# A change to a kernel

A Trainium2 kernel in Tile for eight cores. Each change is traced through the code before it is run; then its result is given, and at the end why.

## The inputs

From the reference program:

~~~python
kernel_name = 'mk_xattn_ffn_d1_seqx_r4_397407'
~~~

The reference program's inputs, by name, type and shape, before any split over the cores:

~~~text
x: bfloat16 [4, 512, 256]
ctx_1024: bfloat16 [4, 512, 256]
mask_BxS2_ff1: bfloat16 [4, 512]
L0_xattn_wq: bfloat16 [256, 256]
L0_xattn_wk: bfloat16 [256, 256]
L0_xattn_wv: bfloat16 [256, 256]
L0_xattn_ln_gamma: bfloat16 [256]
L0_xattn_ln_beta: bfloat16 [256]
L0_xattn_dense_w: bfloat16 [256, 256]
L0_xattn_dense_b: bfloat16 [256]
L0_ffn_gate_w: bfloat16 [8, 256]
L0_ffn_w1: bfloat16 [8, 1024, 256]
L0_ffn_w2: bfloat16 [8, 256, 1024]
~~~

## The kernel

This version passes the check below.

~~~python
import numpy as np
import ml_dtypes
from concourse import mybir, bass
AF = mybir.ActivationFunctionType
OP = mybir.AluOpType
BF = mybir.dt.bfloat16
F32 = mybir.dt.float32
ALL = [list(range(8))]
AX = mybir.AxisListType
CAP = 96
NU = CAP // 16
TH = CAP
TH0 = 64
def input_shard_spec():
    b = ("core_a", "core_b")
    return {
        "ctx_1024": (b, "hbm", None),
        "mask_BxS2_ff1": (b, "hbm"),
    }
def _consts():
    p = np.arange(128)
    blk = (p[:, None] // 16 == p[None, :] // 16).astype(np.float32)
    tri = (p[:, None] < p[None, :]).astype(np.float32)
    iota8 = np.broadcast_to(np.arange(8)[None, :], (128, 8))
    blkq = ((p[:, None] % 32) // 16 == np.arange(32)[None, :] // 16).astype(np.float32)
    iota_ce = np.broadcast_to(np.repeat(np.arange(1, CAP + 1), 8)[None, :], (128, 8 * CAP))
    iota_ce = np.where(iota_ce > TH, -1, iota_ce)
    a, g, m = p // 32, (p // 4) % 8, p % 4
    perm = np.zeros((128, 128))
    perm[p, g * 16 + a * 4 + m] = 1
    return np.concatenate([blkq, iota8, blk, tri, perm, iota_ce], axis=1).astype(ml_dtypes.bfloat16)
NC1 = 32 + 8 + 3 * 128
def kernel(tc, ins, outs):
    nc = tc.nc
    V, S, G, T, SP = nc.vector, nc.scalar, nc.gpsimd, nc.tensor, nc.sync
    x, ctx, msk = ins["x"], ins["ctx_1024"], ins["mask_BxS2_ff1"]
    wq, wk, wv = ins["L0_xattn_wq"], ins["L0_xattn_wk"], ins["L0_xattn_wv"]
    gam, bet = ins["L0_xattn_ln_gamma"], ins["L0_xattn_ln_beta"]
    dw, db = ins["L0_xattn_dense_w"], ins["L0_xattn_dense_b"]
    gw, w1, w2 = ins["L0_ffn_gate_w"], ins["L0_ffn_w1"], ins["L0_ffn_w2"]
    out = outs[0]
    cd = nc.inline_tensor(_consts(), name="ktable")
    S.preload_act_table_set("natural_log_exp_and_others")
    def rsqrt(out_ap, in_ap, eps, scale=1.0):
        S.activation(out=out_ap, in_=in_ap, func=AF.Ln, scale=scale, bias=eps)
        S.activation(out=out_ap, in_=out_ap, func=AF.Exp, scale=-0.5)
    with (
        tc.sbuf_pool(name="sb", bufs=1) as sb,
        tc.tile_pool(name="wk2", bufs=2) as wp,
        tc.psum_pool(name="ps", bufs=1) as ps,
        tc.manual_schedule(),
    ):
        def tp():
            return ps.tile([128, 1024], BF, name="tp", tag="tp", bufs=2)
        def mm():
            return ps.tile([128, 512], F32, name="mm", tag="mm", bufs=4)
        def sm():
            return ps.tile([128, 512], F32, name="sm", tag="sm", bufs=1)
        cst = sb.tile([128, NC1 + 8 * CAP], BF, name="cst")
        ones = sb.tile([128, 128], BF, name="ones")
        ident_t = sb.tile([128, 128], BF, name="ident")
        full0 = sb.tile([128, 1], BF, name="full0")
        pa = sb.tile([128, 128], BF, name="pa")
        pb = sb.tile([128, 128], BF, name="pb")
        warm = sb.tile([128, 512], BF, name="warm")
        ctx_s = sb.tile([128, 2, 256], BF, name="ctx_s")
        x_s = sb.tile([128, 2, 256], BF, name="x_s")
        x_r = sb.tile([128, 2, 256], BF, name="x_r")
        wk_s = sb.tile([128, 2, 256], BF, name="wk_s")
        wv_s = sb.tile([128, 2, 256], BF, name="wv_s")
        wq_s = sb.tile([128, 2, 256], BF, name="wq_s")
        dw_s = sb.tile([128, 2, 256], BF, name="dw_s")
        w1_s = sb.tile([128, 8, 256], BF, name="w1_s")
        w2_s = sb.tile([128, 2, 1024], BF, name="w2_s")
        gw_s = sb.tile([8, 256], BF, name="gw_s")
        msk_s = sb.tile([128, 2], BF, name="msk_s")
        gb = sb.tile([128, 2, 256], BF, name="gb")
        db_s = sb.tile([1, 256], BF, name="db_s")
        KVx = sb.tile([128, 4, 2, 128], BF, name="KVx")
        ident = ident_t[:]
        def keep_warm(n):
            p = ps.tile([128, 512], F32, name="wt", tag="wt", bufs=1)
            for _ in range(n):
                T.matmul(p[:], lhsT=warm[:, 0:128], rhs=warm[:], start=True, stop=True)
        pid = SP.partition_id()
        S.dma_start(out=ctx_s[:], in_=ctx[0, :, :].rearrange("(p j) d -> p j d", j=2))
        S.dma_start(out=wk_s[:], in_=wk[:, :].rearrange("(k p) n -> p k n", p=128))
        S.dma_start(out=wv_s[:], in_=wv[:, :].rearrange("(k p) n -> p k n", p=128))
        xv = x[:, :, :].flatten_outer_dims().rearrange("(s k c i) d -> s c k i d", s=2, k=8, c=8)
        for s_ in range(2):
            SP.dma_start(out=x_s[:, s_, :], in_=xv[s_, pid, :, :, :])
        SP.dma_start(out=wq_s[:], in_=wq[:, :].rearrange("(k p) n -> p k n", p=128))
        SP.dma_start(out=dw_s[:], in_=dw[:, :].rearrange("(k p) n -> p k n", p=128))
        SP.dma_start(out=gw_s[:], in_=gw[:, :])
        SP.dma_start(out=db_s[:], in_=db[:].unsqueeze(0))
        SP.dma_start(out=x_r[:], in_=x[:, :, :].flatten_outer_dims().rearrange("(t p c) d -> c p t d", t=2, c=8)[pid, :, :, :])
        SP.dma_start(out=w1_s[:], in_=w1[pid, :, :].rearrange("(t p) d -> p t d", p=128))
        SP.dma_start(out=w2_s[:], in_=w2[pid, :, :].rearrange("(t p) f -> p t f", p=128))
        V.memset(ones[:], 1.0)
        V.memset(warm[:], 0.0)
        V.memset(full0[:], TH / TH0)
        V.memset(pb[:], -1.0 / 256)
        G.affine_select(out=ident, in_=ones[:], pattern=[[-1, 128]], compare_op=OP.is_equal, fill=0.0, base=0, channel_multiplier=1)
        G.memset(KVx[:], 0.0)
        G.dma_start(out=msk_s[:], in_=msk[0, :].rearrange("(p j) -> p j", j=2))
        G.dma_start(out=gb[:, 0, :], in_=gam[:].partition_broadcast(128))
        G.dma_start(out=gb[:, 1, :], in_=bet[:].partition_broadcast(128))
        G.dma_start(out=cst[:, 0:NC1], in_=cd[:, 0:NC1])
        G.dma_start(out=cst[:, NC1:NC1 + 8 * CAP], in_=cd[:, NC1:NC1 + 8 * CAP])
        V.tensor_tensor(out=pa[:], in0=ident, in1=pb[:], op=OP.add)
        blkq = cst[:, 0:32]
        iota8 = cst[:, 32:40]
        blk = cst[:, 40:168]
        tri = cst[:, 168:296]
        perm = cst[:, 296:424]
        iota_ce = cst[:, NC1:NC1 + 8 * CAP]
        keep_warm(5)
        ctxT = sb.tile([128, 2, 256], BF, name="ctxT")
        for k in range(2):
            p = tp()
            for j in range(2):
                T.transpose(p[:, j * 128:(j + 1) * 128], ctx_s[:, j, k * 128:(k + 1) * 128], ident)
            (V.tensor_copy if k else S.copy)(out=ctxT[:, k, :], in_=p[:, 0:256])
        keep_warm(1)
        em = sb.tile([128, 2], F32, name="em")
        em2 = sb.tile([128, 2], F32, name="em2")
        kp = sb.tile([128, 2, 256], BF, name="kp")
        vv = sb.tile([128, 2, 2, 130], BF, name="vv")
        gq = sb.tile([128, 2, 2, 32], BF, name="gq")
        e2x = sb.tile([128, 2], F32, name="e2x")
        mx_x = sb.tile([128, 2], F32, name="mx_x")
        epx = sb.tile([128, 2], F32, name="epx")
        G.tensor_copy(out=em[:], in_=msk_s[:])
        G.tensor_tensor(out=em2[:], in0=em[:], in1=em[:], op=OP.mult)
        for j in range(2):
            G.tensor_copy(out=vv[:, j, :, 128:129], in_=em[:, j:j + 1].unsqueeze(1).broadcast_to([128, 2, 1]))
            G.tensor_copy(out=vv[:, j, :, 129:130], in_=em2[:, j:j + 1].unsqueeze(1).broadcast_to([128, 2, 1]))
        for q in range(4):
            r = slice(q * 32, (q + 1) * 32)
            G.tensor_tensor(
                out=gq[r, :, :, :].rearrange("p g i n -> p (g i) n"),
                in0=gb[r, :, :].rearrange("p g (i n) -> p (g i) n", i=2)[:, :, q * 32:(q + 1) * 32],
                in1=blkq[r, :].unsqueeze(1).broadcast_to([32, 4, 32]), op=OP.mult)
        xb = sb.tile([128, 2, 256], BF, name="xb")
        st = sb.tile([128, 2, 2, 6], F32, name="stk")
        mv = sb.tile([128, 2, 2, 2], F32, name="mvk")
        rr = sb.tile([128, 2, 2], F32, name="rrk")
        nm = sb.tile([128, 2, 2], F32, name="nmk")
        kts = [sb.tile([128, 256], BF, name=f"kt{j}") for j in range(2)]
        def project(w, j):
            p = mm()
            for k in range(2):
                T.matmul(p[:, 0:256], lhsT=ctxT[:, k, j * 128:(j + 1) * 128], rhs=(wk_s, wv_s)[w][:, k, :], start=(k == 0), stop=(k == 1))
            V.bn_stats(out=st[:, w, j, :], in_=p[:, 0:256])
            V.bn_aggr(out=mv[:, w, j, :], in_=st[:, w, j, :])
            return p
        w1T = sb.tile([128, 2, 1024], BF, name="w1T")
        w2T = sb.tile([128, 8, 256], BF, name="w2T")
        def w_transposes(n):
            p = ps.tile([128, 1024], BF, name="wt", tag="mm", bufs=4)
            for t in range(8):
                src = w1_s[:, t, n * 128:(n + 1) * 128] if n < 2 else w2_s[:, t % 2, ((n - 2) * 4 + t // 2) * 128:((n - 2) * 4 + t // 2 + 1) * 128]
                T.transpose(p[:, t * 128:(t + 1) * 128], src, ident)
            return p
        def w_evac(p, n, h, E):
            dst = (w1T[:, n, :] if n < 2 else w2T[:, (n - 2) * 4:(n - 1) * 4, :].rearrange("p t d -> p (t d)"))[:, h * 512:(h + 1) * 512]
            (S.copy if E is S else E.tensor_copy)(out=dst, in_=p[:, h * 512:(h + 1) * 512])
        gpf = sb.tile([128, 2, 2], F32, name="gpf")
        stq = sb.tile([128, 2, 6], F32, name="stq")
        mvq = sb.tile([128, 2, 2], F32, name="mvq")
        rsq = sb.tile([128, 2], F32, name="rsq")
        nmq = sb.tile([128, 2], F32, name="nmq")
        qn = [sb.tile([128, 256], BF, name=f"qn{t}") for t in range(2)]
        rd = sb.tile([128, 2], F32, name="rd")
        dwc = sb.tile([128, 2, 512], BF, name="dwc")
        dbc = sb.tile([1, 512], BF, name="dbc")
        gc = sb.tile([8, 256], BF, name="gc")
        rg = sb.tile([8, 1], F32, name="rg")
        rb = sb.tile([1, 1], F32, name="rb")
        gT = sb.tile([128, 2, 8], BF, name="gT")
        junk8 = sb.tile([8, 256], BF, name="junk8")
        xT = sb.tile([128, 2, 256], BF, name="xT")
        wq_c = sb.tile([128, 2, 256], BF, name="wq_c")
        pk = [project(0, j) for j in range(2)]
        px = tp()
        for k in range(2):
            for s_ in range(2):
                T.transpose(px[:, (k * 2 + s_) * 128:(k * 2 + s_ + 1) * 128], x_s[:, s_, k * 128:(k + 1) * 128], ident)
        for s_ in range(2):
            junk = wp.tile([128, 256], BF, name="junk")
            S.activation(out=junk[:], in_=x_s[:, s_, :], func=AF.Square, scale=1e-3 / 16, accum_out=e2x[:, s_:s_ + 1])
        pv = [project(1, j) for j in range(2)]
        rsqrt(rr[:, 0, :], mv[:, 0, :, 1], 1e-6)
        S.copy(out=xT[:].rearrange("p k t -> p (k t)"), in_=px[:, 0:512])
        wqp = ps.tile([128, 512], F32, name="wqp", tag="tp", bufs=2)
        for i in range(2):
            for k in range(2):
                T.matmul(wqp[:, i * 256:(i + 1) * 256], lhsT=(pa if i == k else pb)[:], rhs=wq_s[:, k, :], start=(k == 0), stop=(k == 1))
        V.scalar_tensor_tensor(out=nm[:, 0, :], in0=mv[:, 0, :, 0], scalar=-1.0, in1=rr[:, 0, :], op0=OP.mult, op1=OP.mult)
        S.activation(out=kts[0][:], in_=pk[0][:, 0:256], func=AF.Identity, scale=rr[:, 0, 0:1], bias=nm[:, 0, 0:1])
        V.tensor_scalar(out=kts[1][:], in0=pk[1][:, 0:256], scalar1=rr[:, 0, 1:2], scalar2=nm[:, 0, 1:2], op0=OP.mult, op1=OP.add)
        gps = ps.tile([128, 512], F32, name="gps", tag="wt", bufs=1)
        for s_ in range(2):
            for k in range(2):
                T.matmul(gps[:, 4 + s_:5 + s_], lhsT=xT[:, k, s_ * 128:(s_ + 1) * 128], rhs=pb[:, 0:1], start=(k == 0), stop=(k == 1))
        for g in range(2):
            for i in range(2):
                T.matmul(gps[:, g * 2 + i:g * 2 + i + 1], lhsT=gb[0:1, g, i * 128:(i + 1) * 128], rhs=ones[0:1, 0:1], start=True, stop=True)
        S.activation(out=rr[:, 1, :], in_=mv[:, 1, :, 1], func=AF.Ln, bias=1e-6)
        S.activation(out=mx_x[:], in_=gps[:, 4:6], func=AF.Copy, scale=1e-3)
        S.copy(out=gpf[:, 0, :], in_=gps[:, 0:2])
        S.activation(out=gpf[:, 1, :], in_=gps[:, 2:4], func=AF.Copy, bias=1e-6)
        S.activation(out=rr[:, 1, :], in_=rr[:, 1, :], func=AF.Exp, scale=-0.5)
        G.tensor_tensor(out=mx_x[:], in0=mx_x[:], in1=mx_x[:], op=OP.mult)
        G.tensor_tensor(out=epx[:], in0=e2x[:], in1=mx_x[:], op=OP.subtract)
        G.tensor_scalar(out=epx[:], in0=epx[:], scalar1=0.0, scalar2=1e-11, op0=OP.max, op1=OP.add)
        S.copy(out=wq_c[:].rearrange("p k t -> p (k t)"), in_=wqp[:])
        qps = [sm(), ps.tile([128, 512], F32, name="qps1", tag="tp", bufs=2)]
        for s_ in range(2):
            for k in range(2):
                T.matmul(qps[s_][:, 0:256], lhsT=xT[:, k, s_ * 128:(s_ + 1) * 128], rhs=wq_c[:, k, :], start=(k == 0), stop=(k == 1))
        V.tensor_tensor(out=kts[1][:], in0=kts[1][:], in1=gb[:, 0, :], op=OP.mult)
        V.tensor_tensor(out=kts[0][:], in0=kts[0][:], in1=gb[:, 0, :], op=OP.mult)
        V.tensor_tensor(out=rr[:, 1, :], in0=rr[:, 1, :], in1=em2[:], op=OP.mult)
        V.tensor_tensor(out=kts[0][:], in0=kts[0][:], in1=gb[:, 1, :], op=OP.add)
        V.scalar_tensor_tensor(out=nm[:, 1, :], in0=mv[:, 1, :, 0], scalar=-1.0, in1=rr[:, 1, :], op0=OP.mult, op1=OP.mult)
        V.tensor_tensor(out=kts[1][:], in0=kts[1][:], in1=gb[:, 1, :], op=OP.add)
        for j in range(2):
            V.tensor_scalar(out=kp[:, j, :], in0=kts[j][:], scalar1=0.0, scalar2=1e-6, op0=OP.max, op1=OP.add)
        for j in range(2):
            S.activation(out=vv[:, j, :, 0:128], in_=pv[j][:, 0:256].rearrange("p (i n) -> p i n", i=2), func=AF.Identity, scale=rr[:, 1, j:j + 1], bias=nm[:, 1, j:j + 1])
        for s_ in range(2):
            V.bn_stats(out=stq[:, s_, :], in_=qps[s_][:, 0:256])
        for s_ in range(2):
            V.bn_aggr(out=mvq[:, s_, :], in_=stq[:, s_, :])
        kvp = mm()
        for j in range(2):
            for i in range(2):
                T.matmul(kvp[:, i * 130:(i + 1) * 130], lhsT=kp[:, j, i * 128:(i + 1) * 128], rhs=vv[:, j, i, :], start=(j == 0 and i == 0), stop=(j == 1), skip_group_check=True)
        kvv = kvp[:, 0:260].rearrange("p (i n) -> p i n", i=2)
        kvt = sb.tile([128, 2, 32], F32, name="kvt")
        kvb = sb.tile([128, 2, 34], BF, name="kvb")
        for s_ in range(2):
            S.activation(out=rsq[:, s_:s_ + 1], in_=mvq[:, s_, 1:2], func=AF.Ln, bias=epx[:, s_:s_ + 1])
        S.activation(out=rsq[:], in_=rsq[:], func=AF.Exp, scale=-0.5)
        for q in range(4):
            r = slice(q * 32, (q + 1) * 32)
            V.tensor_tensor(out=kvt[r, :, :], in0=kvv[r, :, q * 32:(q + 1) * 32], in1=gq[r, 0, :, :], op=OP.mult)
        V.tensor_copy(out=kvb[:, :, 32:34], in_=kvv[:, :, 128:130])
        V.scalar_tensor_tensor(out=nmq[:], in0=mvq[:, :, 0], scalar=-1.0, in1=rsq[:], op0=OP.mult, op1=OP.mult)
        for i in range(2):
            V.scalar_tensor_tensor(out=kvb[:, i, 0:32], in0=gq[:, 1, i, :], scalar=kvv[:, i, 129:130], in1=kvt[:, i, :], op0=OP.mult, op1=OP.add)
        ekv = sb.tile([128, 8, 68], BF, name="ekv")
        with tc.collective(replica_groups=ALL, shared_outs=[ekv[:]], sems=1) as cc:
            cc.remote_dma_broadcast_einops(ekv[:], kvb[:].rearrange("p i n -> p (i n)"), remote_sem=cc.sems[0], repeat="R p f -> S p R f")
            cc.wait_inc(cc.sems[0], 16, acquire=[ekv[:]])
        S.activation(out=qn[0][:], in_=qps[0][:, 0:256], func=AF.Identity, scale=rsq[:, 0:1], bias=nmq[:, 0:1])
        V.tensor_scalar(out=qn[1][:], in0=qps[1][:, 0:256], scalar1=rsq[:, 1:2], scalar2=nmq[:, 1:2], op0=OP.mult, op1=OP.add)
        wt0 = w_transposes(0)
        w_evac(wt0, 0, 0, V)
        w_evac(wt0, 0, 1, V)
        pq = [tp(), tp()]
        for s_ in range(2):
            for i in range(2):
                T.transpose(pq[i][:, s_ * 128:(s_ + 1) * 128], qn[s_][:, i * 128:(i + 1) * 128], ident)
        zq = [sb.tile([128, 16, 4, 4], BF, name=f"zq{i}") for i in range(2)]
        q1 = sb.tile([128, 16, 4, 2, 4], BF, name="q1")
        for i in range(2):
            zo, zi = zq[i][:].rearrange("p a b m -> p b m a"), pq[i][:, 0:256].rearrange("p (b m a) -> p b m a", b=4, m=4)
            if i:
                V.tensor_scalar(out=zo, in0=zi, scalar1=gpf[:, 0, i:i + 1], scalar2=gpf[:, 1, i:i + 1], op0=OP.mult, op1=OP.add)
            else:
                S.activation(out=zo, in_=zi, func=AF.Identity, scale=gpf[:, 0, i:i + 1], bias=gpf[:, 1, i:i + 1])
        wt1 = w_transposes(1)
        wt2 = w_transposes(2)
        for i in (1, 0):
            V.tensor_scalar(out=q1[:].rearrange("p a b h m -> p h (a b) m")[:, i, :, :], in0=zq[i][:].rearrange("p a b m -> p (a b) m"), scalar1=1e-6, scalar2=None, op0=OP.max)
        ek = ekv[:].rearrange("p (b s) (i n) -> p b s i n", b=4, i=2)
        kss = sb.tile([128, 4, 2], F32, name="kss")
        qs = sb.tile([128, 16, 32], BF, name="qs")
        denp = [sm(), ps.tile([128, 512], F32, name="den1", tag="tp", bufs=2)]
        nump = mm()
        den = sb.tile([128, 512], F32, name="den")
        att = sb.tile([128, 512], BF, name="att")
        attr = sb.tile([128, 2, 16, 16], BF, name="attr")
        attT = sb.tile([128, 2, 2, 128], BF, name="attT")
        for k in range(2):
            junk = wp.tile([128, 256], BF, name="junk")
            S.activation(out=junk[:], in_=dw_s[:, k, :], func=AF.Copy, scale=1.0 / 256, accum_out=rd[:, k:k + 1])
        S.activation(out=junk8[:], in_=gw_s[:], func=AF.Copy, scale=1.0 / 256, accum_out=rg[:])
        S.activation(out=junk8[0:1, :], in_=db_s[:], func=AF.Copy, scale=1.0 / 256, accum_out=rb[:])
        V.tensor_tensor(out=kss[:], in0=ek[:, :, 0, :, 32], in1=ek[:, :, 1, :, 32], op=OP.add)
        for h in range(2):
            V.tensor_tensor(
                out=qs[:, h * 8:(h + 1) * 8, :].rearrange("p a (g m) -> p a g m", m=4),
                in0=q1[:, h * 8:(h + 1) * 8].rearrange("p a b h m -> p a (b h) m"),
                in1=kss[:].rearrange("p b h -> p (b h)").unsqueeze(1).unsqueeze(3).broadcast_to([128, 8, 8, 4]), op=OP.mult)
        for q in range(4):
            r = slice(q * 32, (q + 1) * 32)
            (G if q >= 2 else V).tensor_tensor(out=KVx[r, :, :, q * 32:(q + 1) * 32], in0=ek[r, :, 0, :, 0:32], in1=ek[r, :, 1, :, 0:32], op=OP.add)
        for k in range(2):
            G.tensor_scalar(out=dwc[:, k, 0:256], in0=dw_s[:, k, :], scalar1=rd[:, k:k + 1], scalar2=None, op0=OP.subtract)
        G.tensor_tensor(out=dwc[:, :, 256:512], in0=dwc[:, :, 0:256], in1=gb[:, 0, :].unsqueeze(1).broadcast_to([128, 2, 256]), op=OP.mult)
        G.tensor_tensor(out=xb[:], in0=x_r[:], in1=gb[:, 1, :].unsqueeze(1).broadcast_to([128, 2, 256]), op=OP.add)
        for h in range(2):
            T.matmul(denp[h][:, 0:256], lhsT=blk, rhs=qs[:, h * 8:(h + 1) * 8, :].rearrange("p a g -> p (a g)"), start=True, stop=True)
        V.tensor_scalar(out=dbc[:, 0:256], in0=db_s[:], scalar1=rb[:], scalar2=None, op0=OP.subtract)
        V.tensor_tensor(out=dbc[:, 256:512], in0=dbc[:, 0:256], in1=gb[0:1, 0, :], op=OP.mult)
        V.tensor_scalar(out=gc[:], in0=gw_s[:], scalar1=rg[:], scalar2=None, op0=OP.subtract)
        nv = nump[:].rearrange("p (a b h m) -> p a b h m", a=16, b=4, h=2)
        for b in range(4):
            for i in range(2):
                T.matmul(nv[:, :, b, i, :], lhsT=KVx[:, b, i, :], rhs=q1[:, :, b, i, :], start=True, stop=True)
        for h in range(2):
            S.activation(out=den[:, h * 256:(h + 1) * 256], in_=denp[h][:, 0:256], func=AF.Ln, bias=1e-6)
            S.activation(out=den[:, h * 256:(h + 1) * 256], in_=den[:, h * 256:(h + 1) * 256], func=AF.Exp, scale=-1.0)
        gTp = ps.tile([128, 1024], BF, name="gTp", tag="wt", bufs=1)
        for k in range(2):
            T.transpose(gTp[:, k * 8:(k + 1) * 8], gc[:, k * 128:(k + 1) * 128], ident[0:8, 0:8])
        S.copy(out=gT[:].rearrange("p k e -> p (k e)"), in_=gTp[:, 0:16])
        wt3 = w_transposes(3)
        keep_warm(2)
        w_evac(wt1, 1, 0, S)
        pt = [tp(), tp()]
        for h in range(2):
            V.tensor_tensor(out=att[:, h * 256:(h + 1) * 256], in0=nump[:, h * 256:(h + 1) * 256], in1=den[:, h * 256:(h + 1) * 256], op=OP.mult)
            V.transpose(out=attr[:, :, h * 8:(h + 1) * 8, :].rearrange("p h a e -> p a h e"), in_=att[:, h * 256:(h + 1) * 256])
        ops = [sm(), mm()]
        def attT_half(h):
            for j in range(2):
                T.transpose(pt[h][:, j * 128:(j + 1) * 128], attr[:, j, h * 8:(h + 1) * 8, :].rearrange("p a e -> p (a e)"), perm)
            (V.tensor_copy if h else S.copy)(
                out=attT[:, h, :, :].rearrange("p t (x l m) -> p l (t x) m", l=2, m=4),
                in_=pt[h][:, 0:256].rearrange("p (l x m) -> p l x m", l=2, m=4))
        attT_half(0)
        w_evac(wt1, 1, 1, S)
        w_evac(wt2, 2, 0, S)
        w_evac(wt2, 2, 1, S)
        T.matmul(ops[0][:], lhsT=attT[:, 0, 0, :], rhs=dwc[:, 0, :], start=True, stop=False)
        attT_half(1)
        T.matmul(ops[1][:], lhsT=attT[:, 0, 1, :], rhs=dwc[:, 0, :], start=True, stop=False)
        w_evac(wt3, 3, 0, V)
        for t in range(2):
            T.matmul(ops[t][:], lhsT=ones[0:1, :], rhs=dbc[:], start=False, stop=False)
        x2 = sb.tile([128, 2, 256], BF, name="x2")
        x2T = sb.tile([128, 2, 256], BF, name="x2T")
        lp = sm()
        so = sb.tile([128, 2], F32, name="so")
        p2 = [tp(), tp()]
        for t in range(2):
            T.matmul(ops[t][:], lhsT=attT[:, 1, t, :], rhs=dwc[:, 1, :], start=False, stop=True)
        so2 = sb.tile([128, 6], F32, name="so2")
        so3 = sb.tile([128, 2, 2], F32, name="so3")
        junk = wp.tile([128, 256], BF, name="junk")
        S.activation(out=junk[:], in_=ops[0][:, 0:256], func=AF.Square, scale=1.0 / 16, accum_out=so3[:, 0, 1:2])
        V.bn_stats(out=so2[:], in_=ops[1][:, 0:256])
        V.bn_aggr(out=so3[:, 1, :], in_=so2[:])
        w_evac(wt3, 3, 1, V)
        rsqrt(so[:], so3[:, :, 1], 1e-6)
        for t in range(2):
            V.scalar_tensor_tensor(out=x2[:, t, :], in0=ops[t][:, 256:512], scalar=so[:, t:t + 1], in1=xb[:, t, :], op0=OP.mult, op1=OP.add)
        keep_warm(6)
        for t in range(2):
            for k in range(2):
                T.transpose(p2[t][:, k * 128:(k + 1) * 128], x2[:, t, k * 128:(k + 1) * 128], ident)
            S.copy(out=x2T[:, :, t * 128:(t + 1) * 128], in_=p2[t][:, 0:256].rearrange("p (k n) -> p k n", k=2))
        for t in range(2):
            for k in range(2):
                T.matmul(lp[:, t * 8:(t + 1) * 8], lhsT=x2T[:, k, t * 128:(t + 1) * 128], rhs=gT[:, k, :], start=(k == 0), stop=(k == 1))
        xn3 = sb.tile([128, 2, 256], BF, name="xn3")
        rs3 = sb.tile([128, 2], F32, name="rs3")
        st3 = sb.tile([128, 2, 6], F32, name="st3")
        mv3 = sb.tile([128, 2, 2], F32, name="mv3")
        nm3 = sb.tile([128, 2], F32, name="nm3")
        for t in range(2):
            V.bn_stats(out=st3[:, t, :], in_=x2[:, t, :])
        for t in range(2):
            V.bn_aggr(out=mv3[:, t, :], in_=st3[:, t, :])
        rsqrt(rs3[:], mv3[:, :, 1], 1e-5)
        mx = sb.tile([128, 2, 8], F32, name="mx")
        lg = lp[:, 0:16].rearrange("p (t e) -> p t e", t=2)
        ix = sb.tile([128, 2, 8], mybir.dt.uint32, name="ix")
        ixf = sb.tile([128, 2, 2], F32, name="ixf")
        oh = sb.tile([128, 2, 2, 8], BF, name="oh")
        mask = sb.tile([128, 2, 8], BF, name="mask")
        pm = sb.tile([128, 2, 8], BF, name="pm")
        for t in range(2):
            V.max(out=mx[:, t, :], in_=lg[:, t, :])
        for t in range(2):
            V.max_index(out=ix[:, t, :], in_max=mx[:, t, :], in_values=lg[:, t, :])
        dl = sb.tile([128, 2], F32, name="dl")
        ee = sb.tile([128, 2], F32, name="ee")
        g1 = sb.tile([128, 2, 2], F32, name="g1")
        og = sb.tile([128, 2, 2, 8], BF, name="og")
        gte = sb.tile([128, 2, 8], BF, name="gte")
        G.tensor_tensor(out=dl[:], in0=mx[:, :, 1], in1=mx[:, :, 0], op=OP.subtract)
        V.tensor_copy(out=ixf[:], in_=ix[:, :, 0:2])
        V.scalar_tensor_tensor(out=nm3[:], in0=mv3[:, :, 0], scalar=-1.0, in1=rs3[:], op0=OP.mult, op1=OP.mult)
        for t in range(2):
            S.activation(out=ee[:, t:t + 1], in_=dl[:, t:t + 1], func=AF.Exp, scale=rs3[:, t:t + 1])
        for t in range(2):
            S.activation(out=xn3[:, t, :], in_=x2[:, t, :], func=AF.Identity, scale=rs3[:, t:t + 1], bias=nm3[:, t:t + 1])
        V.tensor_tensor(
            out=oh[:].rearrange("p t s e -> p (t s) e"), in0=iota8.unsqueeze(1).broadcast_to([128, 4, 8]),
            in1=ixf[:].rearrange("p t s -> p (t s)").unsqueeze(2).broadcast_to([128, 4, 8]), op=OP.is_equal)
        V.tensor_tensor(out=mask[:], in0=oh[:, :, 0, :], in1=oh[:, :, 1, :], op=OP.add)
        G.tensor_scalar(out=g1[:, :, 0], in0=ee[:], scalar1=1.0, scalar2=None, op0=OP.add)
        keep_warm(4)
        pp = sm()
        T.matmul(pp[:, 0:8], lhsT=tri, rhs=mask[:, 0, :], start=True, stop=True)
        T.matmul(pp[:, 8:16], lhsT=ones[:], rhs=mask[:, 0, :], start=True, stop=False)
        T.matmul(pp[:, 8:16], lhsT=tri, rhs=mask[:, 1, :], start=False, stop=True)
        for t in range(2):
            T.matmul(pp[0:1, 16:24], lhsT=ones[:, 0:1], rhs=mask[:, t, :], start=(t == 0), stop=(t == 1))
        T.matmul(pp[0:1, 24:32], lhsT=full0[:], rhs=mask[:, 0, :], start=True, stop=True)
        V.reciprocal(out=g1[:, :, 0], in_=g1[:, :, 0])
        V.scalar_tensor_tensor(out=pm[:].rearrange("p t e -> p (t e)"), in0=pp[:, 0:16], scalar=1.0, in1=mask[:].rearrange("p t e -> p (t e)"), op0=OP.add, op1=OP.mult)
        G.tensor_tensor(out=g1[:, :, 1], in0=ee[:], in1=g1[:, :, 0], op=OP.mult)
        G.tensor_tensor(
            out=og[:].rearrange("p t s e -> p (t s) e"), in0=oh[:].rearrange("p t s e -> p (t s) e"),
            in1=g1[:].rearrange("p t s -> p (t s)").unsqueeze(2).broadcast_to([128, 4, 8]), op=OP.mult)
        G.tensor_tensor(out=gte[:], in0=og[:, :, 0, :], in1=og[:, :, 1, :], op=OP.add)
        keep_warm(3)
        sel = sb.tile([128, 2, 8 * CAP], BF, name="sel")
        def select(n):
            for t in range(2):
                if t or n < 2:
                    V.tensor_tensor(
                        out=sel[:, t, n * 256:(n + 1) * 256].rearrange("p (c e) -> p c e", e=8), in0=iota_ce[:, n * 256:(n + 1) * 256].rearrange("p (c e) -> p c e", e=8),
                        in1=pm[:, t, :].unsqueeze(1).broadcast_to([128, 32, 8]), op=OP.is_equal)
        cmx = sb.tile([1, 8], F32, name="cmx")
        cmi = sb.tile([1, 1], mybir.dt.int32, name="cmi")
        xs = [sb.tile([128, 8, 2, 32], BF, name=f"xs{n}") for n in range(3)]
        xr = [sb.tile([128, 8, 2, 32], BF, name=f"xr{n}") for n in range(3)]
        with tc.collective(replica_groups=ALL, shared_outs=[r[:] for r in xr], sems=3) as cc:
            select(0)
            select(1)
            select(2)
            for n in range(3):
                if n == 2:
                    V.max(out=cmx[:], in_=pp[0:1, 16:32])
                    V.tensor_copy(out=cmi[:], in_=cmx[:, 0:1])
                for k in range(2):
                    p = mm()
                    for t in (0, 1) if n < 2 else (1,):
                        T.matmul(p[:, 0:256], lhsT=xn3[:, t, k * 128:(k + 1) * 128], rhs=sel[:, t, n * 256:(n + 1) * 256], start=(t == 0 or n == 2), stop=(t == 1))
                    (V.tensor_copy if k else S.copy)(out=xs[n][:, :, k, :], in_=p[:, 0:256].rearrange("p (c e) -> p e c", e=8))
                cc.remote_dma_broadcast_einops(
                    xr[n][:].rearrange("p r k c -> p r (k c)"), xs[n][:].rearrange("p r k c -> p r (k c)"),
                    remote_sem=cc.sems[n], rearrange="R p S f -> S p R f")
                cc.wait_inc(cc.sems[n], 16, acquire=[xr[n][:]])
        keep_warm(2)
        most = nc.values_load(cmi[:], min_val=0, max_val=256)
        cT = sb.tile([128, 2, NU, 128], BF, name="cT")
        sw = sb.tile([128, 2, 8 * CAP], BF, name="sw")
        NT = (4, NU)
        for t in range(2):
            G.tensor_tensor(
                out=sw[:, t, 0:NT[t] * 128].rearrange("p (c e) -> p c e", e=8), in0=sel[:, t, 0:NT[t] * 128].rearrange("p (c e) -> p c e", e=8),
                in1=gte[:, t, :].unsqueeze(1).broadcast_to([128, NT[t] * 16, 8]), op=OP.mult)
        ys = sb.tile([128, NU, 256], BF, name="ys")
        yr = sb.tile([128, NU, 256], BF, name="yr")
        every = [sb.tile([128, 8, 256], BF, name=f"every{t}") for t in range(2)]
        fin = [sb.tile([128, 256], BF, name=f"fin{t}") for t in range(2)]
        def overflow():
            go = sb.tile([128, 2, 8], F32, name="go")
            xoT = sb.tile([128, 2, 256], BF, name="xoT")
            for t in range(2):
                V.tensor_scalar(out=go[:, t, :], in0=pm[:, t, :], scalar1=(TH0, TH)[t] + 0.5, scalar2=None, op0=OP.is_gt)
            V.tensor_tensor(out=go[:], in0=go[:], in1=gte[:], op=OP.mult)
            acc = sb.tile([128, 2, 256], F32, name="acc")
            V.tensor_copy(out=acc[:], in_=x2[:])
            for t in range(2):
                p = tp()
                for k in range(2):
                    T.transpose(p[:, k * 128:(k + 1) * 128], xn3[:, t, k * 128:(k + 1) * 128], ident)
                V.tensor_copy(out=xoT[:, :, t * 128:(t + 1) * 128], in_=p[:, 0:256].rearrange("p (k n) -> p k n", k=2))
            with tc.For_i(0, 8) as e:
                u1 = wp.tile([128, 8, 256], BF, name="u1")
                u2 = wp.tile([128, 2, 1024], BF, name="u2")
                u1T = wp.tile([128, 2, 1024], BF, name="u1T")
                u2T = wp.tile([128, 8, 256], BF, name="u2T")
                ho = wp.tile([128, 8, 256], BF, name="ho")
                SP.dma_start(out=u1[:], in_=w1[e, :, :].rearrange("(t p) d -> p t d", p=128))
                S.dma_start(out=u2[:], in_=w2[e, :, :].rearrange("(t p) f -> p t f", p=128))
                for n in range(4):
                    p = tp()
                    for t in range(8):
                        src = u1[:, t, n * 128:(n + 1) * 128] if n < 2 else u2[:, t % 2, ((n - 2) * 4 + t // 2) * 128:((n - 2) * 4 + t // 2 + 1) * 128]
                        T.transpose(p[:, t * 128:(t + 1) * 128], src, ident)
                    (V.tensor_copy if n % 2 else S.copy)(out=u1T[:, n, :] if n < 2 else u2T[:, (n - 2) * 4:(n - 1) * 4, :].rearrange("p t d -> p (t d)"), in_=p[:])
                for t in range(8):
                    p = mm()
                    for k in range(2):
                        T.matmul(p[:, 0:256], lhsT=u1T[:, k, t * 128:(t + 1) * 128], rhs=xoT[:, k, :], start=(k == 0), stop=(k == 1))
                    S.activation(out=ho[:, t, :], in_=p[:, 0:256], func=AF.Relu)
                for s_ in range(2):
                    p = mm()
                    for t in range(8):
                        T.matmul(p[:, 0:256], lhsT=ho[:, t, s_ * 128:(s_ + 1) * 128], rhs=u2T[:, t, :], start=(t == 0), stop=(t == 7))
                    V.scalar_tensor_tensor(out=acc[:, s_, :], in0=p[:, 0:256], scalar=go[:, s_, bass.ds(e, 1)], in1=acc[:, s_, :], op0=OP.mult, op1=OP.add)
            V.tensor_copy(out=x2[:], in_=acc[:])
        with tc.collective(replica_groups=ALL, shared_outs=[yr[:], every[0][:], every[1][:]], sems=7) as cc:
            def ret(n, u0, u1):
                cc.remote_dma_broadcast_einops(
                    yr[:, u0:u1, :].rearrange("p u d -> p (u d)"), ys[:, u0:u1, :].rearrange("p u d -> p (u d)"),
                    remote_sem=cc.sems[n], rearrange="R (S c) f -> S (c R) f", sizes={"c": 16})
                cc.wait_inc(cc.sems[n], 16, acquire=[yr[:, u0:u1, :]])
            hT = [sb.tile([128, 8, 2, 128], BF, name=f"hT{n}") for n in range(3)]
            def layer1(n):
                for t in range(8):
                    p = mm()
                    for k in range(2):
                        T.matmul(
                            p[:, 0:256].rearrange("p (u r c) -> p u r c", r=8, c=16), lhsT=w1T[:, k, t * 128:(t + 1) * 128],
                            rhs=xr[n][:, :, k, :].rearrange("p r (u c) -> p u r c", c=16), start=(k == 0), stop=(k == 1))
                    dst = hT[n][:, t, :, :].rearrange("p u c -> p (u c)")
                    if t % 2 == 0:
                        S.activation(out=dst, in_=p[:, 0:256], func=AF.Relu)
                    else:
                        V.tensor_scalar(out=dst, in0=p[:, 0:256], scalar1=0.0, scalar2=None, op0=OP.max)
            def layer2(u):
                p = mm()
                for t in range(8):
                    T.matmul(p[:, 0:256], lhsT=hT[u // 2][:, t, u % 2, :], rhs=w2T[:, t, :], start=(t == 0), stop=(t == 7))
                (V.tensor_copy if u % 2 else S.copy)(out=ys[:, u, :], in_=p[:, 0:256])
            layer1(0)
            layer1(1)
            for t in range(2):
                p = tp()
                for u in range(NT[t]):
                    T.transpose(p[:, u * 128:(u + 1) * 128], sw[:, t, u * 128:(u + 1) * 128], ident)
                (V.tensor_copy if t else S.copy)(out=cT[:, t, 0:NT[t], :].rearrange("p u n -> p (u n)"), in_=p[:, 0:NT[t] * 128])
            with tc.If(most > TH):
                overflow()
            fp = [sm(), ps.tile([128, 512], F32, name="fp1", tag="tp", bufs=2)]
            ov = out[:, :, :].flatten_outer_dims().rearrange("(t p c) d -> t p c d", t=2, c=8)
            def combine(t, u0, u1):
                if u0 == 0:
                    T.matmul(fp[t][:, 0:256], lhsT=ident, rhs=x2[:, t, :], start=True, stop=False)
                for u in range(u0, u1):
                    T.matmul(fp[t][:, 0:256], lhsT=cT[:, t, u, :], rhs=yr[:, u, :], start=False, stop=(u == NT[t] - 1))
            def deliver(n, t, r, E):
                cc.remote_dma_broadcast_einops(every[t][r], fin[t][r], remote_sem=cc.sems[n], repeat="R p f -> S p R f")
                cc.wait_inc(cc.sems[n], 16, acquire=[every[t][r]])
                E.dma_start(out=ov[t, r], in_=every[t][r])
            layer2(0)
            layer2(1)
            ret(0, 0, 2)
            layer2(2)
            layer2(3)
            ret(1, 2, 4)
            layer1(2)
            combine(0, 0, 4)
            V.tensor_copy(out=fin[0][:], in_=fp[0][:, 0:256])
            deliver(2, 0, slice(0, 128), SP)
            layer2(4)
            ret(3, 4, 5)
            combine(1, 0, 4)
            layer2(5)
            ret(4, 5, 6)
            combine(1, 4, 5)
            combine(1, 5, 6)
            S.copy(out=fin[1][:], in_=fp[1][:, 0:256])
            for h in range(2):
                deliver(5 + h, 1, slice(h * 64, (h + 1) * 64), (S, SP)[h])
~~~

## The check

Each version is built for the chip and then run in the instruction-level simulator with its race detector on. The run must end, and the outputs must be finite and agree with the reference within bounds. A version can fail by a data race, a semaphore race, a deadlock, NaN or inf, wrong values, a read of memory that it has not written, or a refusal by the build. The simulator fills memory that was never written with NaN and refuses most reads of bytes that still belong to an earlier tile. Tile gives a tile its slot at its first write; tiles of one tag take their slots in the order in which the code first writes them, while other ready work may be reordered; a deadlock over slots is found when the kernel is built. The race detector takes semaphore waits and drains, with what follows from them, as order. Queue order serves between TensorE's matmuls and transposes, except in the row-tile case below; on another engine it does not order a compute instruction's write after an earlier compute instruction's read, whatever the distance. It also counts as data races, when nothing orders them, two engines on one PSUM bank and 32-partition quadrant, reads included; two matmuls from different row tiles of one tiling mode into one bank and quadrant; and two Pool instructions in which different Q7 cores both read or both write the same 16 partitions, the cores being counted from each operand's start partition. A wait on an engine's compute instruction covers its earlier compute instructions. Most reads of SBUF or PSUM bytes last written under another tensor's name are refused, padding included.

## Change 1, to the kernel above

~~~diff
--- before.py
+++ after.py
@@ -1,6 +1,8 @@
 import numpy as np
 import ml_dtypes
 from concourse import mybir, bass
+from concourse.libnrt import PhysicalAddress
+from concourse.replica_groups import get_dma_mask_from_physical, logical_to_physical_core_id
 AF = mybir.ActivationFunctionType
 OP = mybir.AluOpType
 BF = mybir.dt.bfloat16
@@ -541,8 +543,14 @@
                 for u in range(u0, u1):
                     T.matmul(fp[t][:, 0:256], lhsT=cT[:, t, u, :], rhs=yr[:, u, :], start=False, stop=(u == NT[t] - 1))
             def deliver(n, t, r, E):
-                cc.remote_dma_broadcast_einops(every[t][r], fin[t][r], remote_sem=cc.sems[n], repeat="R p f -> S p R f")
-                cc.wait_inc(cc.sems[n], 16, acquire=[every[t][r]])
+                for arm in tc.SwitchCoreId([mybir.EngineType.Pool]):
+                    me = arm.logical % 8
+                    chip = [logical_to_physical_core_id(arm.logical - me + k, arm.node_id_4) for k in range(8)]
+                    masks = [get_dma_mask_from_physical(k, chip[0]) for k in chip]
+                    to = PhysicalAddress.from_phys(chip[0], node_id=arm.node_id_4)
+                    cc.remote_dma(every[t][r, me, :], fin[t][r], remote_sem=cc.sems[n], pid=to.pnc, routing_id=to.rid, dma_engine_mask=masks[me])
+                    if me == 0:
+                        cc.wait_inc(cc.sems[n], sum(bin(k).count("1") for k in masks), acquire=[every[t][r]])
                 E.dma_start(out=ov[t, r], in_=every[t][r])
             layer2(0)
             layer2(1)
~~~

### Trace

1. Hunks, in diff order.
   - Imports: `PhysicalAddress`, `get_dma_mask_from_physical` and `logical_to_physical_core_id`. They touch no memory.
   - `deliver`: the broadcast of `fin[t][r]` into all cores' `every[t][r]`, with a wait of 16 on every core, becomes a per-core switch on Pool. Each arm sends one `remote_dma` into `every[t][r, me, :]` of core `chip[0]`. Only the arm with `me == 0` keeps a `wait_inc`. The line `E.dma_start(out=ov[t, r], in_=every[t][r])` stays outside the loop over arms. Semaphores touched are `cc.sems[2]`, `[5]` and `[6]`. No PSUM bank, pool tag or tile shape changes.

2. Calls traced.
   - `deliver(2, 0, slice(0, 128), SP)` covers 128 partitions of `every[0]`.
   - `deliver(5, 1, slice(0, 64), S)` covers the lower half of `every[1]`.
   - `deliver(6, 1, slice(64, 128), SP)` covers the upper half.
   - Semaphores 2, 5 and 6 are distinct, and `ret` uses 0, 1, 3 and 4, so no two in-flight deliveries share one.

3. Are the operand shapes legal? `every[t]` is [128, 8, 256], so `every[t][r, me, :]` is [128, 256] for the first call and [64, 256] for the other two. `fin[t][r]` has the same shapes, and both sides are BF in SBUF. The DMA therefore casts nothing and steps partitions only in dim 0. This closes.

4. Is the address the right one?
   - For logical core 0, `me = 0` and `chip[k]` is the physical id of core k. For core 3, `arm.logical - me + k` is again 0..7. For core 7, likewise.
   - All arms therefore name the same `chip[0]`, each in its own slot `me`.
   - The eight writes on core 0 are disjoint: slot 0 takes bytes 0..511 of the row, slot 3 takes 1536..2047, and slot 7 takes 3584..4095. They fill the whole of `every[t][r]` on core 0.

5. Does core 0's wait count fit? Sender `me` uses `dma_engine_mask=masks[me]`, and the wait is the sum of set bits over all eight masks. If each engine in a mask posts one increment, the total is reached only after all senders have finished. The old constant was 16 for eight senders, which matches two engines each. The contents of the masks are not printed. The Trainium skill's DMA page says that only the full count means landed data, and the sum is written as that full count. No shortfall shows in the printed lines.

6. Is `fin` ready, and is `every` on core 0 ordered for its reader? `V.tensor_copy(out=fin[0][:], ...)` and `S.copy(out=fin[1][:], ...)` write all of `fin` before the sends, and the send reads that named tile. On core 0 the wait acquires `every[t][r]` before the following `E.dma_start`. A race there is not supported.

7. What does `E.dma_start` read on cores 1 to 7?
   - The arm for core 1 sends its `fin` to core 0 and skips the wait. Nothing is sent to core 1, because the only destination is `to`, built from `chip[0]`.
   - The writers of `every` in the kernel are `deliver` alone: no memset, and no `ret`, which writes `yr`. `overflow()` writes `acc` and `x2`.
   - The tiles are made by `sb.tile([128, 8, 256], BF, name=f"every{t}")`, each with its own name in a bufs=1 pool, so no earlier delivery has filled them.
   - On core 1 all eight slots of `every[0]`, 4096 bytes per partition, are thus never written. Yet `E.dma_start(out=ov[t, r], in_=every[t][r])` is outside `if me == 0` and outside the switch, so core 1 copies them.
   - Core 4 and core 7 do the same, then again for both halves of `every[1]`.

8. Could the missing wait hang a core instead? Cores 1 to 7 neither wait on `cc.sems[2]` nor receive increments there. Core 0 has senders for its wait. No circular wait follows.

9. Could the faulty reads be harmless? The printed kernel still executes them on seven cores, and `ov` is each such core's view of `out`. Whether the harness compares only core 0 is not printed. A harness taking only core 0, together with a simulator that tolerates copying unwritten bytes, is the only route to a pass.

10. Ranking. The certain fault on every schedule is the first output DMA on cores 1 to 7, on `every[0]`, which reads memory nobody wrote on that core. NaN in `out` would be the same fault seen one instruction later. Mask counts and builder rules for the switch come behind it. The forecast is a refused read of unwritten memory at `E.dma_start` on a core other than 0.

Verdict before the run: it reads memory that it has not written, or goes out of bounds (chance of passing: 27 in 100).

### Result

The version read memory that it had not written, or went out of bounds.

~~~text
concourse.bass_interp.WorkerFailure: Worker process crashed during simulation: 2 (exit code 1), 3 (exit code 1), 4 (exit code 1), 5 (exit code 1), 6 (exit code 1), 7 (exit code 1), 8 (exit code 1)
Worker 2 raised RuntimeError: Attempt to read data for sbuf tensor every0_604 (id: 113) accessed memory that's uninitialized
(The other workers' errors are in this exception's `raised`, and on stderr.)
~~~

## Trying a fix

Step 7 found this fault: sbuf tensor every0_604 is `every[0]`, and the crashed workers 2 to 8 match cores 1 to 7, worker 2 being core 1. The output copy belongs under `if me == 0`, on Pool, the only engine the switch names.

~~~diff
--- before.py
+++ after.py
@@ -552,5 +552,5 @@
                     if me == 0:
                         cc.wait_inc(cc.sems[n], sum(bin(k).count("1") for k in masks), acquire=[every[t][r]])
-                E.dma_start(out=ov[t, r], in_=every[t][r])
+                        G.dma_start(out=ov[t, r], in_=every[t][r])
             layer2(0)
             layer2(1)
~~~

Only core 0 then reads `every`, after its arm's own count, so the unwritten read is gone. The copy on the Pool queue can hold core 0's later sends, but the peers' sends for that same delivery need none of those, so no cycle forms. The main risk is a comparison of `out` on cores 1 to 7, which stays unwritten there. The mask total and a local DMA inside the arm are smaller risks. Chance of passing: 72 in 100.

The patched version passed the check.

The run confirms that confining the output copy to core 0's arm removes the unwritten read, and that the check does not need `out` written on the other seven cores; the patched version was not run on a chip. It cures the fault and waits for no count beyond core 0's own, but that wait now stands in the Pool queue, where it can hold core 0's later sends. It gives up the issue of these copies from S and SP, leaving the parameter `E` unused. The mask contents remain unprinted.

## Why change 1 failed

The deciding rule, that memory never written may as a rule not be read, comes from the stated check. In the passing kernel this DMA was protected on every core: the broadcast filled all of `every[t][r]`, and the `wait_inc` of 16 held the core's reads of it until the data had come. Whether anyone else reads the seven cores' `out` is not printed.

The trace in hindsight. The forecast was right, and step 7 decided it. Step 5's total rests on masks that are not printed, but the announced-count reading it uses is not contradicted. Step 8's conclusion of no hang stands, but its ground that cores 1 to 7 do not wait is false: the arms of those cores announce no count of their own, yet in the failing version the output DMA stands after the join and waits there for the largest count over the arms, and the join pads the other arms up to it. That wait orders the DMA but writes nothing into `every[t]`.

To carry over. When a broadcast to all cores becomes a send to one core, check every later read of the destination on the cores that no longer receive, especially a DMA left outside the per-core branch.
